# A change to a kernel

A Trainium2 kernel in Tile for eight cores. Each change is traced through the code before it is run; then its result is given, and at the end why.

## The inputs

From the reference program:

~~~python
kernel_name = 'mk_sandwich_d1_jaxref_r8_87afa9'
~~~

The reference program's inputs, by name, type and shape, before any split over the cores:

~~~text
L0_attn_x: bfloat16 [8, 1024, 128]
L0_attn_Wq: bfloat16 [128, 512]
L0_attn_Wk: bfloat16 [128, 512]
L0_attn_Wv: bfloat16 [128, 512]
L0_attn_Wa: bfloat16 [128, 512]
L0_attn_ba: bfloat16 [512]
L0_attn_Wo: bfloat16 [512, 128]
L0_attn_gamma: bfloat16 [128]
L0_attn_beta: bfloat16 [128]
L0_ffn_gate_w: bfloat16 [8, 128]
L0_ffn_w_gate: bfloat16 [8, 128, 176]
L0_ffn_w_up: bfloat16 [8, 128, 176]
L0_ffn_w_down: bfloat16 [8, 176, 128]
L0_ffn_sw_gate: bfloat16 [128, 352]
L0_ffn_sw_up: bfloat16 [128, 352]
L0_ffn_sw_down: bfloat16 [352, 128]
~~~

## The kernel

This version passes the check below.

~~~python
from contextlib import ExitStack
import concourse.bass as bass
import concourse.tile as tile
from concourse import mybir
BF = mybir.dt.bfloat16
F32 = mybir.dt.float32
FH = mybir.dt.float16
ALU = mybir.AluOpType
ACT = mybir.ActivationFunctionType
AX = mybir.AxisListType
PE = mybir.EngineType.PE
T = 1024
D = 128
DH = 64
NC = 8
E = 8
LN_EPS = 1e-5
GROUP = [list(range(8))]
ROWS = [128, 128, 96] + [128] * 11
def input_shard_spec():
    return {"L0_attn_x": (("core_a", "core_b", "hbm"), None, None)}
def kernel(tc, ins, outs):
    nc = tc.nc
    out = outs[0]
    V, S, G, P = nc.vector, nc.scalar, nc.gpsimd, nc.tensor
    def bc(ap, shape):
        return ap.broadcast_to(shape)
    with (
        tc.sbuf_pool(name="const", bufs=1) as cst,
        tc.sbuf_pool(name="work", bufs=1) as wk,
        tc.psum_pool(name="ps", bufs=1) as ps,
        ExitStack() as stack,
    ):
        wide = [stack.enter_context(tc.psum_pool(name="wide", bufs=1))]
        def big(name, dtype=F32, shape=None):
            return wide[0].tile(shape or [128, 1024], dtype, name=name, tag="big", bufs=3)
        def single(name, tag, dtype=F32, shape=None):
            return wide[0].tile(shape or [128, 512], dtype, name=name, tag=tag, bufs=3 if tag == "g" else 2)
        def small(name, dtype=F32, shape=None):
            return ps.tile(shape or [128, 512], dtype, name=name, tag="small", bufs=2)
        x = cst.tile([128, NC, D], BF, name="x")
        gam = cst.tile([128, 1], BF, name="gam")
        bet = cst.tile([128, 1], BF, name="bet")
        wz = cst.tile([128, 512], BF, name="wz")
        bap = cst.tile([128, 512], BF, name="bap")
        ws = {n: cst.tile([128, 512], BF, name=n) for n in ("Wa", "Wk", "Wq", "Wv")}
        wo = cst.tile([128, 4, 128], BF, name="wo")
        gw = cst.tile([E, D], BF, name="gw")
        wg = cst.tile([128, 14, 128], BF, name="wg")
        wu = cst.tile([128, 14, 128], BF, name="wu")
        wd = cst.tile([128, 14, 128], BF, name="wd")
        def load_inputs():
            V.memset(wz[:], 0.0)
            V.memset(bap[:], 0.0)
            xsrc = ins["L0_attn_x"][0, :, :].rearrange("(h p c) d -> p h c d", h=2, p=128)
            nc.sync.dma_start(out=x[:, 0:4, :], in_=xsrc[:, 0, :, :])
            nc.scalar.dma_start(out=x[:, 4:8, :], in_=xsrc[:, 1, :, :])
            nc.sync.dma_start(out=gam[:], in_=ins["L0_attn_gamma"][:].unsqueeze(1))
            nc.sync.dma_start(out=bet[:], in_=ins["L0_attn_beta"][:].unsqueeze(1))
            nc.sync.dma_start(out=ws["Wa"][:], in_=ins["L0_attn_Wa"][:, :])
            nc.sync.dma_start(out=bap[0:1, :], in_=ins["L0_attn_ba"][:].unsqueeze(0))
            for n in ("Wk", "Wq", "Wv"):
                nc.sync.dma_start(out=ws[n][:], in_=ins["L0_attn_" + n][:, :])
            nc.sync.dma_start(out=wo[:], in_=ins["L0_attn_Wo"][:, :].rearrange("(h p) d -> p h d", p=128))
            nc.sync.dma_start(out=gw[:], in_=ins["L0_ffn_gate_w"][:, :])
        def load_ffn():
            sd = ins["L0_ffn_sw_down"]
            ed = ins["L0_ffn_w_down"].rearrange("e f d -> f e d")
            nc.sync.dma_start(out=wd[:, 0:2, :], in_=sd[0:256, :].rearrange("(a f) d -> f a d", a=2))
            nc.sync.dma_start(out=wd[0:96, 2, :], in_=sd[256:352, :])
            nc.sync.dma_start(out=wd[:, 3:11, :], in_=ed[0:128, :, :])
            for t in range(3):
                nc.sync.dma_start(out=wd[:, 11 + t, :], in_=ins["L0_ffn_w_down"][:, 128 + 16 * t:144 + 16 * t, :])
            for w, sn, en in ((wg, "sw_gate", "w_gate"), (wu, "sw_up", "w_up")):
                s_ = ins["L0_ffn_" + sn]
                e_ = ins["L0_ffn_" + en].rearrange("e d f -> d e f")
                nc.sync.dma_start(out=w[:, 0:2, :], in_=s_[:, 0:256].rearrange("d (a f) -> d a f", a=2))
                nc.sync.dma_start(out=w[:, 2, 0:96], in_=s_[:, 256:352])
                nc.sync.dma_start(out=w[:, 3:11, :], in_=e_[:, :, 0:128])
                for t in range(3):
                    nc.sync.dma_start(out=w[:, 11 + t, :].rearrange("d (e j) -> d e j", e=E), in_=e_[:, :, 128 + 16 * t:144 + 16 * t])
        ident = cst.tile([128, 128], BF, name="ident")
        idh = cst.tile([128, 128], FH, name="idh")
        nidh = cst.tile([128, 128], FH, name="nidh")
        tri = cst.tile([128, 128], BF, name="tri")
        trc = cst.tile([128, 128], BF, name="trc")
        row0 = cst.tile([128, 128], BF, name="row0")
        ones2 = cst.tile([128, 2], BF, name="ones2")
        mhalf = cst.tile([128, 8], F32, name="mhalf")
        epsc = cst.tile([128, 1], F32, name="epsc")
        gamf = cst.tile([128, 1], F32, name="gamf")
        betf = cst.tile([128, 1], F32, name="betf")
        def constants():
            G.memset(ident[:], 0.0)
            G.affine_select(out=ident[:], in_=ident[:], compare_op=ALU.not_equal, fill=1.0, base=0,
                            pattern=[[-1, 128]], channel_multiplier=1)
            G.memset(tri[:], 1.0)
            G.affine_select(out=tri[:], in_=tri[:], compare_op=ALU.is_ge, fill=0.0, base=0,
                            pattern=[[1, 128]], channel_multiplier=-1)
            V.memset(mhalf[:], -0.5)
            V.memset(ones2[:], 0.0)
            V.memset(ones2[0:64, 0:1], 1.0)
            V.memset(ones2[64:128, 1:2], 1.0)
            V.memset(row0[:], 0.0)
            V.memset(row0[0:1, :], 1.0)
            V.memset(epsc[:], LN_EPS)
            V.tensor_copy(idh[:], ident[:])
            V.tensor_scalar(out=nidh[:], in0=ident[:], scalar1=-0.5, scalar2=None, op0=ALU.mult)
        def late_constants():
            V.tensor_scalar(out=trc[:], in0=tri[:], scalar1=-0.5, scalar2=None, op0=ALU.add)
            for hp in range(4):
                V.memset(Dg[hp][:, 0:1], 0.0)
            G.memset(wd[96:128, 2, :], 0.0)
        st = wk.tile([128, NC, 6], F32, name="st")
        mv = wk.tile([128, NC, 2], F32, name="mv")
        ve = wk.tile([128, 2, NC], F32, name="ve")
        rs = wk.tile([128, 2, NC], F32, name="rs")
        xc = wk.tile([128, NC, D], F32, name="xc")
        z = wk.tile([128, NC, D], FH, name="z")
        xa = wk.tile([128, NC, D], FH, name="xa")
        xnT = wk.tile([128, T], FH, name="xnT")
        sp = wk.tile([128, NC, 512], BF, name="sp")
        Sl = [wk.tile([128, DH, 3], FH, name=f"Sl{hp}") for hp in range(4)]
        Su = [wk.tile([128, DH, 4], FH, name=f"Su{hp}") for hp in range(4)]
        oT = wk.tile([128, 4, T], FH, name="oT")
        ss = wk.tile([128, 3, NC], F32, name="ss")
        rr = wk.tile([128, 3, NC], F32, name="rr")
        x1c = wk.tile([128, NC, D], F32, name="x1c")
        x1 = wk.tile([128, NC, D], F32, name="x1")
        hb = wk.tile([128, NC, D], FH, name="hb")
        hT = wk.tile([128, T], FH, name="hT")
        junk = wk.tile([128, 128], F32, name="junk")
        cw = wk.tile([128, NC, E], BF, name="cw")
        cT = wk.tile([E, T], BF, name="cT")
        cd = nc.dram_tensor("cdram", [E, T], BF)
        cb = wk.tile([128, E, T], BF, name="cb")
        woc = cst.tile([128, 4, 128], FH, name="woc")
        wdc = cst.tile([128, 14, 128], BF, name="wdc")
        gwT = cst.tile([128, E], BF, name="gwT")
        PIECES = [(0, 0, 4), (1, 0, 2), (1, 2, 2)]
        res = [wk.tile([128, n, D], BF, name=f"res{k}") for k, (_, _, n) in enumerate(PIECES)]
        allr = [wk.tile([128, 8, n, D], BF, name=f"allr{k}") for k, (_, _, n) in enumerate(PIECES)]
        def ln_stats(c):
            V.bn_stats(out=st[:, c, :], in_=x[:, c, :])
        def ln_rs(a, n, on_act):
            sl = slice(a, a + n)
            for c in range(a, a + n):
                V.bn_aggr(out=mv[:, c, :], in_=st[:, c, :])
            V.tensor_scalar(out=ve[:, 0, sl], in0=mv[:, sl, 1], scalar1=1.0 + LN_EPS, scalar2=LN_EPS * LN_EPS,
                            op0=ALU.mult, op1=ALU.add)
            if on_act:
                S.activation(out=ve[:, 0, sl], in_=ve[:, 0, sl], func=ACT.Ln)
                S.activation(out=rs[:, 0, sl], in_=ve[:, 0, sl], func=ACT.Exp, scale=-0.5)
            else:
                G.tensor_tensor(out=rs[:, 0, sl], in0=ve[:, 0, sl], in1=mhalf[:, 0:n], op=ALU.pow)
        def ln_z(c, eng):
            eng.tensor_scalar(out=z[:, c, :], in0=x[:, c, :], scalar1=mv[:, c, 0:1], scalar2=rs[:, 0, c:c + 1],
                              op0=ALU.subtract, op1=ALU.mult)
        zp = {}
        def ln_t(c):
            if c % 2 == 0:
                zp[c // 2] = small("zp", FH, [128, 256])
            P.transpose(zp[c // 2][:, (c % 2) * 128:(c % 2 + 1) * 128], z[:, c, :], idh[:])
        def ln_evac(h, j, on_act):
            o = xnT[:, h * 512:(h + 1) * 512].rearrange("d (p c) -> d c p", c=4)[:, 2 * j:2 * j + 2, :]
            i = zp[2 * h + j][:].rearrange("d (c p) -> d c p", c=2)
            if on_act:
                S.activation(out=o, in_=i, func=ACT.Identity, scale=gamf[:], bias=betf[:])
            else:
                V.tensor_scalar(out=o, in0=i, scalar1=gamf[:], scalar2=betf[:], op0=ALU.mult, op1=ALU.add)
        def gates(c):
            ap_ = big("aps", shape=[128, 2, 512])
            for i in range(2):
                P.matmul(ap_[:, i, :], xnT[:, (c + i) * 128:(c + i + 1) * 128], ws["Wa"][:], start=True, stop=False)
                P.matmul(ap_[:, i, :], row0[:], bap[:], start=False, stop=True)
            S.activation(out=sp[:, c:c + 2, :], in_=ap_[:], func=ACT.Softplus, scale=-1.0)
        def gates1(c):
            ap_ = big("aps", shape=[128, 512])
            P.matmul(ap_[:], xnT[:, c * 128:(c + 1) * 128], ws["Wa"][:], start=True, stop=False)
            P.matmul(ap_[:], row0[:], bap[:], start=False, stop=True)
            S.activation(out=sp[:, c, :], in_=ap_[:], func=ACT.Softplus, scale=-1.0)
        def proj_half(t, w, hp, i):
            P.matmul(t[:, i * 512:(i + 1) * 512], ws[w][:, hp * 128:(hp + 1) * 128], xnT[:, i * 512:(i + 1) * 512],
                     start=True, stop=True)
        def proj(w, hp, name):
            t = big(name)
            for i in range(2):
                proj_half(t, w, hp, i)
            return t
        sq01 = [wk.tile([128, T], BF, name=f"sq{hp}", tag="sq", bufs=4) for hp in range(2)]
        sq23 = wk.tile([128, 2, T], BF, name="sq23", tag="ek", bufs=2)
        sq = [sq01[0][:], sq01[1][:], sq23[:, 0, :], sq23[:, 1, :]]
        def ksquare(hp, kp, eng):
            kc = wk.tile([128, T], BF, name="kc", tag="ktT", bufs=2)
            V.tensor_copy(kc[:], kp[:])
            eng.tensor_tensor(out=sq[hp], in0=kc[:], in1=kc[:], op=ALU.mult)
        kc0 = wk.tile([128, T], BF, name="kc", tag="ktT", bufs=2)
        def ksquare_half(i):
            t, c = small("knh"), slice(i * 512, (i + 1) * 512)
            P.matmul(t[:], ws["Wk"][:, 0:128], xnT[:, c], start=True, stop=True)
            V.tensor_copy(kc0[:, c], t[:])
            V.tensor_tensor(out=sq01[0][:, c], in0=kc0[:, c], in1=kc0[:, c], op=ALU.mult)
        def ksquare23_mm(i):
            t = big("kn", shape=[128, 2, 512])
            for j in range(2):
                P.matmul(t[:, j, :], ws["Wk"][:, (2 + j) * 128:(3 + j) * 128], xnT[:, i * 512:(i + 1) * 512], start=True, stop=True)
            return t
        def ksquare23(i, t, on_act):
            if on_act:
                S.activation(out=sq23[:, :, i * 512:(i + 1) * 512], in_=t[:], func=ACT.Square)
            else:
                kc23[i] = wk.tile([128, 2, 512], BF, name="kc", tag="ktT", bufs=2)
                V.tensor_copy(kc23[i][:], t[:])
        kc23 = {}
        def ksquare23_mul(i):
            V.tensor_tensor(out=sq23[:, :, i * 512:(i + 1) * 512], in0=kc23[i][:], in1=kc23[i][:], op=ALU.mult)
        lnr = {}
        nps = {}
        def norms_mm(hps):
            np_ = small("nps")[:, 0:16 * len(hps)].rearrange("p (c n) -> p c n", c=NC)
            nps[hps[0]] = np_
            for j, hp in enumerate(hps):
                for c in range(NC):
                    P.matmul(np_[:, c, 2 * j:2 * j + 2], sq[hp][:, c * 128:(c + 1) * 128], ones2[:], start=True, stop=True,
                             skip_group_check=True)
        def norms_ln(hps):
            nrm = wk.tile([128, NC, 2 * len(hps)], F32, name=f"nrm{hps[0]}")
            ln = wk.tile([128, NC, 2 * len(hps)], FH, name=f"lnr{hps[0]}")
            V.tensor_scalar(out=nrm[:], in0=nps[hps[0]], scalar1=1e-24, scalar2=None, op0=ALU.max)
            S.activation(out=ln[:], in_=nrm[:], func=ACT.Ln)
            for j, hp in enumerate(hps):
                lnr[hp] = ln[:, :, 2 * j:2 * j + 2]
        qt = [wk.tile([128, T], BF, name=f"qt{hp}") for hp in range(4)]
        kt = [wk.tile([128, T], BF, name=f"kt{hp}") for hp in range(4)]
        vv = [wk.tile([128, NC, 2, DH], FH, name=f"v{hp}") for hp in range(4)]
        Dg = [wk.tile([128, NC], F32, name=f"Dg{hp}") for hp in range(4)]
        l1s, lbs, eqs, eks, kTs = {}, {}, {}, {}, {}
        def decay_sum(hp):
            l1s[hp] = big("l1")
            for c in range(NC):
                P.matmul(l1s[hp][:, c * 128:(c + 1) * 128], sp[:, c, hp * 128:(hp + 1) * 128], trc[:], start=(c % 4 == 0), stop=False,
                         skip_group_check=True)
        def norm_spread(hp, eng):
            lbs[hp] = wk.tile([128, NC, 2, DH], FH, name="lb", tag="sq", bufs=4)
            eng.tensor_copy(lbs[hp][:], bc(lnr[hp].unsqueeze(3), [128, NC, 2, DH]))
        def decay_q(hp):
            eqs[hp] = wk.tile([128, T], F32, name="eq", bufs=2)
            S.activation(out=eqs[hp][:], in_=l1s[hp][:], func=ACT.Exp, scale=-1.0)
        def decay_acc(hp):
            for c in range(NC):
                P.matmul(l1s[hp][:, c * 128:(c + 1) * 128], lbs[hp][:, c, :, :], nidh[:], start=False, stop=True,
                         skip_group_check=True)
        def decay_k(hp):
            eks[hp] = wk.tile([128, T], F32, name="ek", bufs=2)
            S.activation(out=eks[hp][:], in_=l1s[hp][:], func=ACT.Exp)
        def chunk_decay(hp):
            G.tensor_tensor(out=Dg[hp][:, 1:NC], in0=eqs[hp][:, 127:T - 128:128], in1=eqs[hp][:, 255:T:128], op=ALU.mult)
        qps = {}
        def q_mm(hp):
            qps[hp] = proj("Wq", hp, "qp")
        def q_dve(hp):
            V.tensor_tensor(out=qt[hp][:], in0=qps[hp][:], in1=eqs[hp][:], op=ALU.mult)
        kps = {}
        def k_mm(hp):
            kps[hp] = proj("Wk", hp, "kp")
        def k_dve(hp):
            V.tensor_tensor(out=kt[hp][:], in0=kps[hp][:], in1=eks[hp][:], op=ALU.mult)
        def vproj(hp):
            hs = slice(hp * 128, (hp + 1) * 128)
            vp = big("vp", shape=[128, NC, 2, DH])
            for c in range(NC):
                P.matmul(vp[:, c, :, :], xnT[:, c * 128:(c + 1) * 128], ws["Wv"][:, hs], start=True, stop=True)
            S.activation(out=vv[hp][:], in_=vp[:], func=ACT.Copy)
        tps = {}
        def ktrans(hp):
            ktrans_mm(hp)
            ktrans_copy(hp)
        def ktrans_mm(hp):
            tp = small("tp", BF, [128, NC, 128])
            for c in range(NC):
                P.transpose(tp[:, c, :], kt[hp][:, c * 128:(c + 1) * 128], ident[:])
            tps[hp] = tp
        def ktrans_copy(hp):
            tp = tps[hp]
            kTs[hp] = wk.tile([128, NC, 128], BF, name="ktT", tag="ktT", bufs=2)
            S.activation(out=kTs[hp][:], in_=tp[:], func=ACT.Copy)
        Dbs = {}
        def spread_decay(hp):
            Dbs[hp] = wk.tile([128, DH, NC - 1], F32, name="Db", bufs=4)
            G.tensor_copy(Dbs[hp][:], bc(Dg[hp][:, 0:NC - 1].unsqueeze(1), [128, DH, NC - 1]))
        ups = {}
        def states(hp):
            up = small("up", shape=[128, DH, NC - 1])
            for c in range(NC - 1):
                for e in range(2):
                    P.matmul(up[64 * e:64 * e + 64, :, c], kTs[hp][:, c, 64 * e:64 * e + 64], vv[hp][:, c, e, :],
                             start=True, stop=True, skip_group_check=True)
            ups[hp] = up
        def states_scan(hp):
            Db, up = Dbs[hp], ups[hp]
            Sh = wk.tile([128, DH, NC - 1], F32, name="Sh", bufs=2)
            V.tensor_tensor_scan(out=Sh[:].rearrange("p i c -> p (i c)"), data0=Db[:].rearrange("p i c -> p (i c)"),
                                 data1=up[:].rearrange("p i c -> p (i c)"), initial=0.0, op0=ALU.mult, op1=ALU.add)
            for t, a, b in ((Sl, 0, 3), (Su, 3, 7)):
                eng = V if hp == 3 and a == 0 else G
                eng.tensor_tensor(out=t[hp][:], in0=Sh[:, :, a:b],
                                  in1=bc(Dg[hp][:, a + 1:b + 1].unsqueeze(1), [128, DH, b - a]), op=ALU.mult)
        Ats = {}
        def scores(hp, h, pool_mask=False):
            sc = big("sc", shape=[128, 2, 4, 128])
            for i in range(4):
                c = 4 * h + i
                for e in range(2):
                    P.matmul(sc[:, e, i, :], kt[hp][64 * e:64 * e + 64, c * 128:(c + 1) * 128],
                             qt[hp][64 * e:64 * e + 64, c * 128:(c + 1) * 128], start=True, stop=True)
            At = wk.tile([128, 2, 4, 128], FH, name="At", bufs=5)
            Ats[hp, h] = At
            a8, s8 = At[:].rearrange("p e c t -> p (e c) t"), sc[:].rearrange("p e c t -> p (e c) t")
            if pool_mask:
                Af = wk.tile([128, 8, 128], F32, name="Af", tag=("ek" if hp == 2 else "eq"), bufs=2)
                S.activation(out=Af[:], in_=s8, func=ACT.Copy)
                G.affine_select(out=a8, in_=Af[:], compare_op=ALU.is_ge, fill=0.0, base=0, pattern=[[0, 8], [1, 128]],
                                channel_multiplier=-1)
            else:
                V.tensor_tensor(out=a8, in0=s8, in1=bc(tri[:].unsqueeze(1), [128, 8, 128]), op=ALU.mult)
        ops_ = {}
        def outputs(hp, h, alloc=None):
            op_, At = (alloc or small)("op", shape=[128, 4, 128]), Ats[hp, h]
            op_ = op_ if alloc else op_[:]
            ops_[hp, h] = op_
            first = [True, True]
            for i in range(4):
                c = 4 * h + i
                for e in range(2):
                    P.matmul(op_[64 * e:64 * e + 64, i, :], vv[hp][:, c, e, :], At[:, e, i, :],
                             start=first[e], stop=(c == 0), skip_group_check=True)
                    first[e] = False
            for c in range(max(1, 4 * h), 4 * h + 4):
                for e in range(2):
                    sb = Sl[hp][64 * e:64 * e + 64, :, c - 1] if c < 4 else Su[hp][64 * e:64 * e + 64, :, c - 4]
                    P.matmul(op_[64 * e:64 * e + 64, c % 4, :], sb,
                             qt[hp][64 * e:64 * e + 64, c * 128:(c + 1) * 128],
                             start=False, stop=True, skip_group_check=True)
        def out_copy(hp, h):
            S.activation(out=oT[:, hp, h * 512:(h + 1) * 512], in_=ops_[hp, h], func=ACT.Copy)
        wm = wk.tile([128, 18], F32, name="wm")
        def row_means(src, a, b, o):
            V.tensor_reduce(out=wm[:, o + a:o + b], in_=src[:, a:b, :], axis=AX.X, op=ALU.add)
        tsum = cb[:, 0:3, :].rearrange("p a t -> p (a t)")[:, 0:2304].bitcast(F32).rearrange("p (r w) -> p r w", r=18)
        def row_means_pool():
            G.tensor_tensor(out=tsum[:, 0:4, :], in0=wo[:, :, 0:64], in1=wo[:, :, 64:128], op=ALU.add)
            G.tensor_tensor(out=tsum[:, 4:18, :], in0=wd[:, :, 0:64], in1=wd[:, :, 64:128], op=ALU.add)
        def row_means_pool2():
            w = 32
            while w > 1:
                G.tensor_tensor(out=tsum[:, :, 0:w], in0=tsum[:, :, 0:w], in1=tsum[:, :, w:2 * w], op=ALU.add)
                w //= 2
            G.tensor_tensor(out=wm[:].unsqueeze(2), in0=tsum[:, :, 0:1], in1=tsum[:, :, 1:2], op=ALU.add)
        def center(dst, src, a, b, o):
            G.tensor_scalar(out=wm[:, o + a:o + b], in0=wm[:, o + a:o + b], scalar1=1.0 / D, scalar2=None, op0=ALU.mult)
            G.tensor_tensor(out=dst[:, a:b, :], in0=src[:, a:b, :], in1=bc(wm[:, o + a:o + b].unsqueeze(2), [128, b - a, 128]),
                            op=ALU.subtract)
        def residuals():
            G.tensor_scalar(out=ve[:, 1, :], in0=mv[:, :, 1], scalar1=LN_EPS, scalar2=None, op0=ALU.add)
            G.tensor_scalar(out=va[:], in0=mv[:, :, 1], scalar1=1.0 + LN_EPS, scalar2=None, op0=ALU.add)
            G.tensor_tensor(out=xc[:], in0=x[:], in1=bc(mv[:, :, 0:1], [128, NC, D]), op=ALU.subtract)
        def residual_rs():
            S.activation(out=ve[:, 1, :], in_=ve[:, 1, :], func=ACT.Ln)
            S.activation(out=rs[:, 1, :], in_=ve[:, 1, :], func=ACT.Exp, scale=-0.5)
        def residual_xa():
            G.tensor_tensor(out=xa[:], in0=xc[:], in1=bc(rs[:, 1, :].unsqueeze(2), [128, NC, D]), op=ALU.mult)
        def rsq(k, h, on_act, a=0, n=4):
            sl = slice(4 * h + a, 4 * h + a + n)
            if on_act:
                S.activation(out=ss[:, k, sl], in_=ss[:, k, sl], func=ACT.Ln, bias=epsc[:])
                S.activation(out=rr[:, k, sl], in_=ss[:, k, sl], func=ACT.Exp, scale=-0.5)
            else:
                G.tensor_scalar(out=ss[:, k, sl], in0=ss[:, k, sl], scalar1=LN_EPS, scalar2=None, op0=ALU.add)
                G.tensor_tensor(out=rr[:, k, sl], in0=ss[:, k, sl], in1=mhalf[:, 0:n], op=ALU.pow)
        def mean_sq(k, c, src):
            S.activation(out=junk[:], in_=src, func=ACT.Square, scale=float(D) ** -0.5, accum_out=ss[:, k, c:c + 1])
        rps, ms = {}, {}
        def rp(h, i):
            return rps[h, i // 2][:, i % 2, :]
        def mid_wo(h, hps, blocks=range(4)):
            for i in blocks:
                if 0 in hps and i % 2 == 0:
                    if h == 1 and i == 2:
                        rps[h, 1] = wide[0].tile([128, 2, 128], F32, name="rpb", tag="y", bufs=1)
                    else:
                        rps[h, i // 2] = (big if h == 0 else small)("rp", shape=[128, 2, 128])
                if 0 in hps:
                    P.matmul(rp(h, i), idh[:], xa[:, 4 * h + i, :], start=(i % 2 == 0), stop=False, skip_group_check=True)
            for hp in hps:
                for i in blocks:
                    P.matmul(rp(h, i), oT[:, hp, h * 512 + i:(h + 1) * 512:4], woc[:, hp, :], start=False, stop=(hp == 3),
                             skip_group_check=True)
        dots = wk.tile([128, NC], F32, name="dots")
        jd = wk.tile([128, 128], F32, name="jd")
        va = wk.tile([128, NC], F32, name="va")
        r1 = wk.tile([128, NC], F32, name="r1")
        def mid_sq(h, i):
            mean_sq(0, 4 * h + i, rp(h, i))
        def mid_dot(h, i):
            c = 4 * h + i
            V.tensor_tensor_reduce(out=jd[:], in0=rp(h, i), in1=xc[:, c, :], scale=2.0 / D, scalar=0.0,
                                   op0=ALU.mult, op1=ALU.add, accum_out=dots[:, c:c + 1])
        def mid_sums(h, p=0, q=4):
            for a, b in ((0, 2), (1, 3), (2, 0), (3, 1))[p:q]:
                mid_sq(h, a)
                mid_dot(h, b)
        def mid_q(h, eng):
            sl = slice(4 * h, 4 * h + 4)
            if eng is V:
                V.scalar_tensor_tensor(out=dots[:, sl], in0=rr[:, 0, sl], scalar=-LN_EPS, in1=dots[:, sl], op0=ALU.mult, op1=ALU.add)
                mid_x1(h, 0)
                V.tensor_tensor(out=dots[:, sl], in0=dots[:, sl], in1=rr[:, 0, sl], op=ALU.mult)
                mid_x1(h, 1)
                V.tensor_tensor(out=dots[:, sl], in0=dots[:, sl], in1=va[:, sl], op=ALU.add)
                S.activation(out=ss[:, 1, sl], in_=dots[:, sl], func=ACT.Ln)
                S.activation(out=rr[:, 1, sl], in_=ss[:, 1, sl], func=ACT.Exp, scale=-0.5)
                mid_x1(h, 2)
                mid_x1(h, 3)
            else:
                G.tensor_scalar(out=r1[:, sl], in0=rr[:, 0, sl], scalar1=-LN_EPS, scalar2=None, op0=ALU.mult)
                G.tensor_tensor(out=dots[:, sl], in0=r1[:, sl], in1=dots[:, sl], op=ALU.add)
                G.tensor_tensor(out=dots[:, sl], in0=dots[:, sl], in1=rr[:, 0, sl], op=ALU.mult)
                G.tensor_tensor(out=dots[:, sl], in0=dots[:, sl], in1=va[:, sl], op=ALU.add)
                G.tensor_tensor(out=rr[:, 1, sl], in0=dots[:, sl], in1=mhalf[:, 0:4], op=ALU.pow)
        def mid_x1(h, i):
            c = 4 * h + i
            V.scalar_tensor_tensor(out=x1c[:, c, :], in0=rp(h, i), scalar=rr[:, 0, c:c + 1], in1=xc[:, c, :],
                                   op0=ALU.mult, op1=ALU.add)
        hps_ = {}
        def mid_hb(h, i, on_act):
            c = 4 * h + i
            if on_act:
                S.activation(out=hb[:, c, :], in_=x1c[:, c, :], func=ACT.Copy, scale=rr[:, 1, c:c + 1])
            else:
                V.tensor_scalar(out=hb[:, c, :], in0=x1c[:, c, :], scalar1=rr[:, 1, c:c + 1], scalar2=None, op0=ALU.mult)
        def mid_t(h, i):
            if h not in hps_:
                hps_[h] = small("hp", FH, [128, 512])
            P.transpose(hps_[h][:, i * 128:(i + 1) * 128], hb[:, 4 * h + i, :], idh[:])
        def mid_ht(h, on_act):
            if on_act:
                S.activation(out=hT[:, h * 512:(h + 1) * 512], in_=hps_[h][:], func=ACT.Copy)
            else:
                V.tensor_copy(hT[:, h * 512:(h + 1) * 512], hps_[h][:])
        def mid_res(h):
            sl = slice(4 * h, 4 * h + 4)
            G.tensor_tensor(out=x1[:, sl, :], in0=x1c[:, sl, :], in1=bc(mv[:, sl, 0:1], [128, 4, D]), op=ALU.add)
        def mid_logits(h):
            ms[h] = small("lp")
            lp = ms[h][:, 0:32].rearrange("p (c e) -> p c e", c=4)
            for i in range(4):
                P.matmul(lp[:, i, :], hT[:, h * 512 + i * 128:h * 512 + (i + 1) * 128], gwT[:], start=True, stop=True,
                         skip_group_check=True)
        us, mks, xes = {}, {}, {}
        def new_xe(h, e):
            xes[h, e] = wk.tile([128, 512], BF, name="xe", bufs=10)
            return xes[h, e]
        def mid_route(h):
            sl = slice(4 * h, 4 * h + 4)
            lp = ms[h][:, 0:32].rearrange("p (c e) -> p c e", c=4)
            m8 = wk.tile([128, 4, 8], F32, name=f"m8_{h}")
            for i in range(4):
                V.max(out=m8[:, i, :], in_=lp[:, i, :])
            sm = wk.tile([128, 4, 1], F32, name=f"sm{h}")
            u = wk.tile([128, 4, E], F32, name=f"u{h}")
            mk = wk.tile([128, 4, E], F32, name=f"mk{h}")
            V.tensor_tensor(out=sm[:], in0=m8[:, :, 0:1], in1=m8[:, :, 1:2], op=ALU.add)
            V.scalar_tensor_tensor(out=u[:], in0=lp, scalar=-2.0, in1=bc(sm[:], [128, 4, E]), op0=ALU.mult, op1=ALU.add)
            V.tensor_tensor(out=mk[:], in0=lp, in1=bc(m8[:, :, 1:2], [128, 4, E]), op=ALU.is_ge)
            V.tensor_scalar(out=mk[:], in0=mk[:], scalar1=1.25, scalar2=None, op0=ALU.mult)
            us[h], mks[h] = u, mk
        def mid_route2(h):
            sl = slice(4 * h, 4 * h + 4)
            u, mk = us[h], mks[h]
            S.activation(out=u[:], in_=u[:], func=ACT.Tanh, scale=-0.5)
            V.scalar_tensor_tensor(out=cw[:, sl, :], in0=u[:], scalar=1.0, in1=mk[:], op0=ALU.add, op1=ALU.mult)
        def spread_cw(h, e):
            t = single("cbp", "u" if e == 1 else "g", shape=[128, 4, 128])
            for i in range(4):
                P.matmul(t[:, i, :], bc(cw[:, 4 * h + i, e:e + 1], [128, 128]), ident[:], start=True, stop=True)
            return t
        def copy_cw(h, e, t):
            S.activation(out=cb[:, e, h * 512:(h + 1) * 512].rearrange("p (i t) -> p i t", i=4), in_=t[:], func=ACT.Copy)
        def scale_x_direct(h, e, t):
            V.tensor_tensor(out=new_xe(h, e)[:].rearrange("p (i t) -> p i t", i=4),
                            in0=hT[:, h * 512:(h + 1) * 512].rearrange("p (i t) -> p i t", i=4), in1=t[:], op=ALU.mult)
        cbp = {}
        def mid_cast(h, on_act, parts):
            ts = slice(h * 512, (h + 1) * 512)
            cp = ms[h][0:E, 128:384].bitcast(BF)
            for i in range(4):
                P.transpose(cp[:, i * 128:(i + 1) * 128], cw[:, 4 * h + i, :], ident[:])
            if on_act:
                S.activation(out=cT[:, ts], in_=cp, func=ACT.Copy)
            else:
                V.tensor_copy(cT[:, ts], cp)
            nc.sync.dma_start(out=cd[:, ts], in_=cT[:, ts])
            for a, b in parts:
                if a is None:
                    cbp[h] = wk.tile([128, 512], BF, name="cbp", bufs=2)
                    nc.sync.dma_start(out=cbp[h][:], in_=cd[:, ts].unsqueeze(1).broadcast_to([E, 16, 512]))
                else:
                    nc.sync.dma_start(out=cb[:, a:b, ts], in_=cd[a:b, ts].unsqueeze(0).broadcast_to([128, b - a, 512]))
        yps, hhs = {}, {}
        def ffn_begin(h):
            if h == 0:
                yps[0] = small("yp", shape=[128, 4, 128])
        def yp(h, i):
            return yps[0][:, i, :] if h == 0 else yps[1][i // 2][:, i % 2, :]
        def res_at(h, i):
            return res[0][:, i, :] if h == 0 else res[1 + i // 2][:, i % 2, :]
        def scale_x(h, e, eng):
            ts = slice(h * 512, (h + 1) * 512)
            eng.tensor_tensor(out=new_xe(h, e)[:], in0=hT[:, ts], in1=cb[:, e, ts], op=ALU.mult)
        def ffn_gate(h, f, a=0, w=512, mid=None):
            ts = slice(h * 512 + a, h * 512 + a + w)
            n = ROWS[f]
            sg = wk.tile([128, 512], BF, name="sgp" if f >= 11 else "sg", bufs=3 if f >= 11 else 5)
            g = single("g", "g")
            P.matmul(g[0:n, 0:w], wg[:, f, 0:n], hT[:, ts], start=True, stop=True)
            if mid:
                mid()
            S.activation(out=sg[0:n, 0:w], in_=g[0:n, 0:w], func=ACT.Silu)
            return sg
        def scale_g(sg, h):
            G.tensor_tensor(out=sg[:], in0=sg[:], in1=cbp[h][:], op=ALU.mult)
        def ffn_lin(h, f, a=0, w=512):
            ts = slice(h * 512 + a, h * 512 + a + w)
            n = ROWS[f]
            u = single("u", "g" if h == 1 and f in (8, 10) else "u")
            x_ = xes[h, f - 3][:, a:a + w] if 3 <= f < 11 else hT[:, ts]
            P.matmul(u[0:n, 0:w], wu[:, f, 0:n], x_, start=True, stop=True)
            return u
        def ffn_mul(h, f, sg, u, a=0, w=512):
            n = ROWS[f]
            hh = wk.tile([128, 512], BF, name="hh", bufs=4)
            if h == 1 and (f >= 11 or f >= 7 and a == 0):
                ub = wk.tile([128, 512], BF, name="ub", bufs=2)
                S.activation(out=ub[:, 0:w], in_=u[:, 0:w], func=ACT.Copy)
                u = ub
            V.tensor_tensor(out=hh[0:n, 0:w], in0=u[0:n, 0:w], in1=sg[0:n, 0:w], op=ALU.mult)
            hhs[h, f, a] = hh
        def ffn_up(h, f, a=0, w=512):
            sg = ffn_gate(h, f, a, w)
            ffn_mul(h, f, sg, ffn_lin(h, f, a, w), a, w)
        def ffn_down(h, f, a=0, w=512):
            n = ROWS[f]
            for i in range(w // 128):
                P.matmul(yp(h, a // 128 + i), hhs[h, f, a][0:n, i * 128:(i + 1) * 128], wdc[0:n, f, :],
                         start=(f == 0 and (i == 0 or (h == 1 and i == 2))), stop=(f == (13 if h == 0 else 10)), skip_group_check=True)
        def ffn_ss(h, i):
            mean_sq(2, 4 * h + i, yp(h, i))
        def ffn_res(h, i):
            c = 4 * h + i
            V.scalar_tensor_tensor(out=res_at(h, i), in0=yp(h, i), scalar=rr[:, 2, c:c + 1], in1=x1[:, c, :],
                                   op0=ALU.mult, op1=ALU.add)
        with tc.manual_schedule():
            load_inputs()
            S.preload_act_table_set("natural_log_exp_and_others")
            constants()
            sink = big("sink")
            def warm(n):
                for _ in range(n):
                    P.matmul(sink[:, 0:512], wz[:, 0:128], wz[:], start=True, stop=True)
            warm(9)
            for c in range(4):
                ln_stats(c)
            ln_rs(0, 4, True)
            S.preload_act_table_set("softplus")
            ln_stats(4)
            ln_stats(5)
            for c in range(4):
                ln_z(c, V)
                ln_t(c)
            V.tensor_copy(gamf[:], gam[:])
            V.tensor_copy(betf[:], bet[:])
            ln_evac(0, 0, False)
            ln_evac(0, 1, True)
            warm(3)
            ln_rs(4, 2, False)
            ln_stats(6)
            ln_stats(7)
            ln_rs(6, 2, False)
            gates(0)
            for c in (4, 5):
                ln_z(c, V)
                ln_t(c)
            gates(2)
            for c in (6, 7):
                ln_z(c, V)
                ln_t(c)
            ln_evac(1, 0, False)
            ln_evac(1, 1, False)
            kp0 = ksquare23_mm(0)
            ksquare23(0, kp0, False)
            ksquare_half(0)
            late_constants()
            residuals()
            load_ffn()
            row_means_pool()
            gates1(4)
            gates1(5)
            ksquare_half(1)
            gates1(6)
            gates1(7)
            kn1 = proj("Wk", 1, "kn")
            decay_sum(0)
            norms_mm([0])
            kp1 = ksquare23_mm(1)
            gt = small("gt", BF, [128, E])
            P.transpose(gt[:], gw[:], ident[0:E, 0:E])
            S.preload_act_table_set("natural_log_exp_and_others")
            norms_ln([0])
            norm_spread(0, G)
            decay_q(0)
            ksquare(1, kn1, V)
            ksquare23(1, kp1, True)
            q_mm(0)
            norms_mm([1])
            q_dve(0)
            decay_acc(0)
            decay_k(0)
            norms_ln([1])
            norm_spread(1, G)
            ksquare23_mul(0)
            V.tensor_copy(gwT[:], gt[:])
            k_mm(0)
            k_dve(0)
            decay_sum(1)
            decay_q(1)
            chunk_decay(0)
            spread_decay(0)
            chunk_decay(1)
            vproj(0)
            decay_acc(1)
            decay_k(1)
            q_mm(1)
            ktrans_mm(0)
            q_dve(1)
            k_mm(1)
            norms_mm([2, 3])
            norms_ln([2, 3])
            norm_spread(2, G)
            norm_spread(3, G)
            spread_decay(1)
            row_means_pool2()
            ktrans_copy(0)
            k_dve(1)
            scores(0, 0)
            for i in range(1, 4):
                if i < 3:
                    decay_sum(i + 1)
                    decay_q(i + 1)
                    chunk_decay(i + 1)
                if i == 1:
                    residual_rs()
                if i == 3:
                    vproj(3)
                    ktrans(3)
                    scores(3, 0)
                states(i - 1)
                states_scan(i - 1)
                if i < 3:
                    vproj(i)
                    decay_acc(i + 1)
                    decay_k(i + 1)
                    q_mm(i + 1)
                    q_dve(i + 1)
                    k_mm(i + 1)
                if i == 3:
                    scores(1, 1, True)
                    states(3)
                    states_scan(3)
                    scores(2, 1, True)
                    mid_wo(0, [0])
                if i >= 2:
                    outputs(i - 2, 0)
                    out_copy(i - 2, 0)
                if i < 3:
                    spread_decay(i + 1)
                if i == 1:
                    residual_xa()
                if i == 2:
                    center(woc, wo, 0, 4, 0)
                if i < 3:
                    ktrans(i)
                    k_dve(i + 1)
                    scores(i, 0)
            scores(0, 1)
            outputs(2, 0)
            out_copy(2, 0)
            outputs(3, 0)
            out_copy(3, 0)
            scores(3, 1)
            mid_wo(0, [1, 2, 3])
            for a in (0, 2):
                mid_sq(0, a)
                mid_sq(0, a + 1)
                mid_dot(0, a)
                mid_dot(0, a + 1)
            rsq(0, 0, True)
            outputs(0, 1)
            out_copy(0, 1)
            outputs(1, 1)
            out_copy(1, 1)
            op21 = big("op", shape=[128, 4, 128])
            outputs(2, 1, lambda name, shape: op21[:])
            mid_q(0, V)
            out_copy(2, 1)
            outputs(3, 1)
            out_copy(3, 1)
            S.preload_act_table_set("silu_and_others")
            hps_[0] = small("hp", FH, [128, 512])
            def warm_t(n):
                for _ in range(n):
                    P.transpose(hps_[0][:, 384:512], idh[:], idh[:])
            warm_t(10)
            for i in range(4):
                mid_hb(0, i, False)
                mid_t(0, i)
            mid_ht(0, False)
            mid_res(0)
            center(wdc, wd, 0, 5, 4)
            center(wdc, wd, 5, 14, 4)
            mid_logits(0)
            stack.close()
            wide[0] = stack.enter_context(tc.psum_pool(name="ffn", bufs=1, reuse_waits="tile"))
            ffn_begin(0)
            sg = ffn_gate(0, 0)
            u = ffn_lin(0, 0)
            mid_route(0)
            mid_route2(0)
            ffn_mul(0, 0, sg, u)
            ffn_up(0, 1)
            mid_wo(1, [0, 1, 2, 3], (2, 3))
            mid_cast(0, True, [(4, 5), (5, 6), (6, 8), (None, None)])
            t0, t1 = spread_cw(0, 0), spread_cw(0, 1)
            scale_x_direct(0, 0, t0)
            scale_x_direct(0, 1, t1)
            ffn_up(0, 2)
            t2 = spread_cw(0, 2)
            copy_cw(0, 2, t2)
            sg = ffn_gate(0, 3)
            u = ffn_lin(0, 3)
            t3 = spread_cw(0, 3)
            copy_cw(0, 3, t3)
            scale_x(0, 2, V)
            scale_x(0, 3, G)
            ffn_mul(0, 3, sg, u)
            mid_wo(1, [0, 1, 2, 3], (0, 1))
            mid_sums(1, 0, 2)
            ffn_down(0, 0)
            tiles = [(0, f, 0, 512) for f in (0, 1, 2, 3, 4, 5, 6, 7, 8, 11, 9, 12, 10, 13)]
            tiles += [(1, f, 0, 512) for f in (0, 1, 2, 3, 4, 5, 6, 11, 12, 13)]
            tiles += [(1, f, a, 256) for a in (0, 256) for f in (7, 8, 9, 10)]
            todo, gated = {}, {}
            def at(n, fn, *args):
                todo.setdefault(n, []).append((fn, args))
            mids = {8: [(mid_route2, (1,))]}
            at(2, scale_x, 0, 4, V)
            at(1, mid_sums, 1, 2, 4)
            at(1, rsq, 0, 1, False)
            at(1, mid_q, 1, G)
            at(2, scale_x, 0, 5, V)
            for i in range(4):
                at(3 + i // 2, mid_x1, 1, i)
                at(5 + i // 2, mid_hb, 1, i, True)
            at(7, mid_logits, 1)
            at(7, mid_route, 1)
            at(8, mid_res, 1)
            at(9, mid_cast, 1, True, [(2, 4), (None, None), (4, 8)])
            def direct1(e):
                scale_x_direct(1, e, spread_cw(1, e))
            def gate_packed(h, f):
                gated[h, f, 0, 512] = ffn_gate(h, f)
            def gate_wide(h, f):
                sg = ffn_gate(h, f)
                for a in (0, 256):
                    gated[h, f, a, 256] = sg[:, a:a + 256]
            for f in range(7, 11):
                at(11 + f, gate_wide, 1, f)
            def scale_packed(h, f):
                scale_g(gated[h, f, 0, 512], h)
            at(9, direct1, 0)
            at(12, gate_packed, 1, 11)
            at(10, direct1, 1)
            at(15, gate_packed, 1, 12)
            at(16, gate_packed, 1, 13)
            at(16, scale_packed, 1, 12)
            at(16, scale_packed, 1, 13)
            at(16, scale_x, 1, 7, G)
            for n, f in ((3, 11), (4, 12), (7, 13)):
                at(n, gate_packed, 0, f)
                at(n, scale_packed, 0, f)
                if f == 11:
                    at(3, scale_x, 0, 6, G)
                    at(4, scale_x, 0, 7, G)
            at(14, scale_x, 1, 2, V)
            at(14, scale_x, 1, 3, G)
            for e, n in ((4, 18), (5, 19), (6, 20)):
                at(n, scale_x, 1, e, V)
            for i in range(4):
                at(14, ffn_ss, 0, i)
                at(17, ffn_res, 0, i)
            at(14, rsq, 2, 0, False)
            at(14, scale_packed, 1, 11)
            for i in range(2):
                at(28 + i, ffn_ss, 1, i)
                at(30, ffn_res, 1, i)
            at(29, rsq, 2, 1, False, 0, 2)
            last = len(tiles) - 1
            lins = {}
            def mid_h1(n):
                lins[tiles[n + 2]] = ffn_lin(*tiles[n + 2])
                for i in range(4):
                    mid_t(1, i)
                mid_ht(1, True)
            for n in range(1, last + 1):
                if n == 7:
                    gated[tiles[10]] = ffn_gate(*tiles[10], mid=lambda: mid_h1(n))
                elif n + 3 <= last and tiles[n + 3][3] == 512 and tiles[n + 3] not in gated:
                    gated[tiles[n + 3]] = ffn_gate(*tiles[n + 3])
                for m in [n + 2] if n < 20 else [n + 2, n + 3] if n == 20 else [n + 3]:
                    if not 4 <= m <= last:
                        continue
                    t = tiles[m]
                    u = lins.get(t) or ffn_lin(*t)
                    for fn, args in mids.get(n, []):
                        fn(*args)
                    ffn_mul(t[0], t[1], gated[t], u, *t[2:])
                if n == 13:
                    yps[1] = [small("yp1", shape=[128, 2, 128]), wide[0].tile([128, 2, 128], F32, name="yp2", tag="y", bufs=1)]
                ffn_down(*tiles[n])
                for fn, args in todo.get(n, []):
                    fn(*args)
            for i in (2, 3):
                ffn_ss(1, i)
            rsq(2, 1, False, 2, 2)
            for i in (2, 3):
                ffn_res(1, i)
        with tc.collective(replica_groups=GROUP, shared_outs=[a[:] for a in allr], sems=len(PIECES)) as cc:
            for k in range(len(PIECES)):
                inc = cc.remote_dma_broadcast_einops(allr[k][:], res[k][:], remote_sem=cc.sems[k], repeat="R p c d -> S p R c d")
                cc.wait_inc(cc.sems[k], inc, acquire=[allr[k][:]])
        for k, (h, a, n) in enumerate(PIECES):
            dst = out[:, h * 512:(h + 1) * 512, :].rearrange("r (p c) d -> p r c d", c=4)
            for q in range(2):
                (nc.sync, nc.scalar if k == len(PIECES) - 1 else nc.sync)[q].dma_start(out=dst[:, 4 * q:4 * q + 4, a:a + n, :], in_=allr[k][:, 4 * q:4 * q + 4, :, :])
~~~

## The check

Each version is built for the chip and then run in the instruction-level simulator with its race detector on. The run must end, and the outputs must be finite and agree with the reference within bounds. A version can fail by a data race, a semaphore race, a deadlock, NaN or inf, wrong values, a read of memory that it has not written, or a refusal by the build. The simulator fills memory that was never written with NaN and refuses most reads of bytes that still belong to an earlier tile. Tile gives a tile its slot at its first write; tiles of one tag take their slots in the order in which the code first writes them, while other ready work may be reordered; a deadlock over slots is found when the kernel is built.

## Change 1, to the kernel above

~~~diff
--- before.py
+++ after.py
@@ -1,6 +1,8 @@
 from contextlib import ExitStack
 import concourse.bass as bass
 import concourse.tile as tile
+from concourse.libnrt import PhysicalAddress, logical_to_physical_core_id
+from concourse.replica_groups import get_dma_mask_from_physical
 from concourse import mybir
 BF = mybir.dt.bfloat16
 F32 = mybir.dt.float32
@@ -845,8 +847,18 @@
                 ffn_res(1, i)
         with tc.collective(replica_groups=GROUP, shared_outs=[a[:] for a in allr], sems=len(PIECES)) as cc:
             for k in range(len(PIECES)):
-                inc = cc.remote_dma_broadcast_einops(allr[k][:], res[k][:], remote_sem=cc.sems[k], repeat="R p c d -> S p R c d")
-                cc.wait_inc(cc.sems[k], inc, acquire=[allr[k][:]])
+                pass
+            for arm in tc.SwitchCoreId([mybir.EngineType.Pool]):
+                base, rank = arm.logical - arm.logical % 8, arm.logical % 8
+                phys = [logical_to_physical_core_id(base + r, arm.node_id_4) for r in range(8)]
+                root = PhysicalAddress.from_phys(phys[0], node_id=arm.node_id_4)
+                masks = [get_dma_mask_from_physical(p, phys[0]) or 0xFFFF for p in phys]
+                for k in range(len(PIECES)):
+                    cc.remote_dma(allr[k][:, rank, :, :], res[k][:], remote_sem=cc.sems[k], pid=root.pnc, routing_id=root.rid,
+                                  dma_engine_mask=masks[rank])
+                if rank == 0:
+                    for k in range(len(PIECES)):
+                        cc.wait_inc(cc.sems[k], sum(bin(m).count("1") for m in masks), acquire=[allr[k][:]])
         for k, (h, a, n) in enumerate(PIECES):
             dst = out[:, h * 512:(h + 1) * 512, :].rearrange("r (p c) d -> p r c d", c=4)
             for q in range(2):
~~~

### Trace

1. The diff by hunk.
   - Imports: `PhysicalAddress`, `logical_to_physical_core_id` and `get_dma_mask_from_physical` are added. No memory is touched.
   - Inside `tc.collective`: the loop with `cc.remote_dma_broadcast_einops` and `cc.wait_inc` becomes `pass`. That touches `allr[0..2]`, `res[0..2]` and `cc.sems[0..2]`.
   - New `tc.SwitchCoreId([mybir.EngineType.Pool])`: one arm per core, with `base`, `rank`, `phys`, `root` and `masks`.
   - In each arm, three `cc.remote_dma` calls go from `res[k]` to `allr[k][:, rank, :, :]` with `pid=root.pnc, routing_id=root.rid`.
   - Under `if rank == 0`: three `cc.wait_inc` calls with `sum(bin(m).count("1") for m in masks)`.
   - The output loop after the collective is unchanged: on every core it reads `allr[k]` and writes `out`.

2. Shapes of the new transfers. `PIECES = [(0,0,4),(1,0,2),(1,2,2)]`. `res[0]` is [128,4,128] bf16, 1024 B per partition; `res[1]` and `res[2]` are 512 B. `allr[0]` is [128,8,4,128], 8 KiB per partition; the others are 4 KiB. The slice `allr[0][:, rank, :, :]` is [128,4,128], equal to `res[0]`. For rank 0 it covers bytes 0..1023 of the tile, for rank 3 bytes 3072..4095, for rank 7 bytes 7168..8191. The eight slices are disjoint and fill the tile once. For k=1 the slices are 512 B and again fill 4096 B. Source and destination are both SBUF and both bf16, so no cast is asked for. Shape and bounds close.

3. Are the sources complete when sent? `res_at(h, i)` maps h=0 to `res[0][:, i, :]` and h=1 to `res[1 + i // 2][:, i % 2, :]`. `ffn_res(0, i)` runs for i=0..3 at step 17, `ffn_res(1, 0)` and `ffn_res(1, 1)` at step 30, and `ffn_res(1, 2)` and `ffn_res(1, 3)` after the loop. All eight blocks are written before the collective in code order, and the remote DMA names `res[k][:]` as its operand, so Tile sees the dependency. This part holds.

4. Which core receives? Within one group, logical ids 0..7 give `base = 0` and `rank = 0..7`. `phys[0]` is the physical id of logical 0, and `root` is built from `phys[0]` in every arm, not from the arm's own core. Arm 0 therefore writes slot 0 on core 0, arm 3 writes slot 3 on core 0, and arm 7 writes slot 7 on core 0. No arm names `phys[1]` to `phys[7]` as a destination. The removed call used `repeat="R p c d -> S p R c d"`, a broadcast in which each source row R reached every destination S. The new form is a gather onto one core.

5. Semaphore values on core 0. For each k, eight senders post on `cc.sems[k]`. `masks[r]` has one bit per engine used by sender r, and a zero or None mask becomes 0xFFFF, 16 bits. The awaited value is the sum of the popcounts: 128 if all masks are full, less otherwise. Would each sender post one per engine in its mask? The Trainium skill's DMA page says each participating engine's last descriptor posts a strongly ordered +1, and that HWDGE has the sequencer fill in 16 − k. How `cc.remote_dma` posts under a mask is not printed. The old code used the returned `inc`; this one computes its own. The sum is consistent with one post per masked engine, but no line proves it. No failure can be drawn from it.

6. Are the three semaphores kept apart? k=0 uses `cc.sems[0]`, k=1 `cc.sems[1]`, k=2 `cc.sems[2]`. Each has one total, awaited only when all eight senders have posted, so increments for one piece cannot satisfy another's wait. Because the full total is required, arrival order among senders does not matter.

7. Could core 0 hang? Its arm first issues its own three sends and then waits, and no other arm holds a `wait_inc`. Cores 1..7 execute no `wait_inc` at all. With the sum of step 5 right, no cycle is visible.

8. The removed waits. The old code ran `cc.wait_inc(cc.sems[k], inc, acquire=[allr[k][:]])` on all eight cores for all three pieces. Now only arm 0 has it. On cores 1..7 no wait covers `allr`, and by step 4 nothing arrives there either.

9. Who else writes `allr` on cores 1..7? Its names occur in the declaration, `allr = [wk.tile([128, 8, n, D], BF, name=f"allr{k}") ...]`, in `shared_outs`, in the arms and in the final loop. There is no memset, and not even the core's own rows are copied locally: core 3's rows go to core 0's slot 3. Pool `wk` has `bufs=1` and each `allr{k}` name is its own tag, so no earlier tile's slot is shared. Those bytes are untouched memory on seven cores, which the simulator holds as NaN.

10. Who reads them? `for k, (h, a, n) in enumerate(PIECES)` lies outside the switch and outside any rank test. On core 5, for k=0 and q=0, `nc.sync` sends `allr[0][:, 0:4, :, :]` to `dst[:, 0:4, 0:4, :]`; q=1 sends rows 4..7; k=2, q=1 does the same from `nc.scalar`. All of core 5's `out` comes from these DMAs. A DMA copy moves the NaN pattern into the output unchanged.

11. Could `out` on cores 1..7 be irrelevant? No printed line limits the comparison to core 0. The check says the outputs must be finite, and the prior kernel gave every core the full result. If only core 0's output were compared, steps 2, 3 and 6 would let it through. That remains the one route to a pass.

12. Weighing. The unproved semaphore total of step 5 is only a possibility. The unwritten `allr` on seven of eight cores is certain on every schedule, and the final DMAs carry it into `out`. Its root is a read of never-written memory; because such memory is NaN and a DMA merely copies it, the expected symptom is non-finite output on cores 1..7. The forecast is a failure by NaN, with a never-written-read report as the close alternative.

Verdict before the run: it produces NaN or inf (chance of passing: 27 in 100).

### Result

The version read memory that it had not written, or went out of bounds.

~~~text
concourse.bass_interp.WorkerFailure: Worker process crashed during simulation: 3 (exit code 1), 5 (exit code 1), 7 (exit code 1)
Worker 3 raised RuntimeError: Attempt to read data for sbuf tensor allr2_167 (id: 67) accessed memory that's uninitialized
(The other workers' errors are in this exception's `raised`, and on stderr.)
~~~

## Trying a fix

Steps 4, 9 and 10 found it: workers 3, 5 and 7 crashed, and worker 3's uninitialized `allr2_167` (id 67) is piece k=2. The repair tried here delivers all eight slices to every core and announces each receiver's own total; limiting output to core 0 would leave seven `out` buffers unwritten.

~~~diff
--- before.py
+++ after.py
@@ -852,12 +852,12 @@
                 base, rank = arm.logical - arm.logical % 8, arm.logical % 8
                 phys = [logical_to_physical_core_id(base + r, arm.node_id_4) for r in range(8)]
-                root = PhysicalAddress.from_phys(phys[0], node_id=arm.node_id_4)
-                masks = [get_dma_mask_from_physical(p, phys[0]) or 0xFFFF for p in phys]
+                peers = [PhysicalAddress.from_phys(p, node_id=arm.node_id_4) for p in phys]
+                masks = [get_dma_mask_from_physical(p, phys[rank]) or 0xFFFF for p in phys]
                 for k in range(len(PIECES)):
-                    cc.remote_dma(allr[k][:, rank, :, :], res[k][:], remote_sem=cc.sems[k], pid=root.pnc, routing_id=root.rid,
-                                  dma_engine_mask=masks[rank])
-                if rank == 0:
-                    for k in range(len(PIECES)):
-                        cc.wait_inc(cc.sems[k], sum(bin(m).count("1") for m in masks), acquire=[allr[k][:]])
+                    for p, peer in zip(phys, peers):
+                        cc.remote_dma(allr[k][:, rank, :, :], res[k][:], remote_sem=cc.sems[k], pid=peer.pnc, routing_id=peer.rid,
+                                      dma_engine_mask=get_dma_mask_from_physical(phys[rank], p) or 0xFFFF)
+                for k in range(len(PIECES)):
+                    cc.wait_inc(cc.sems[k], sum(bin(m).count("1") for m in masks), acquire=[allr[k][:]])
         for k, (h, a, n) in enumerate(PIECES):
             dst = out[:, h * 512:(h + 1) * 512, :].rearrange("r (p c) d -> p r c d", c=4)
~~~

Every core now receives eight disjoint slices per piece, and its reads of `allr` wait for the mask total of its own eight senders. Each arm issues 24 sends instead of three. The main risk is a count that differs from the popcount, or arms whose totals differ so that the join pads some cores beyond what arrives. A route between two non-root cores may also be refused. These risks leave a pass more likely than not. Chance of passing: 66 in 100.

The patched version passed the check.

The run confirms that every core's `allr` is written before it is read and that the popcount totals are met; the patched version was not run on a chip. It does not prove the per-pair masks or the per-core totals separately. Two points of the try need correction. The reads of `allr` after the join wait for the largest total over the arms, not for each core's own total. The join pads the smaller totals up to that one, so differing totals would not by themselves leave a core waiting. The patch cures the fault. It keeps the explicit `cc.remote_dma` calls and gives up the single root: 24 sends per arm replace three, and all arms announce waits.

## Why change 1 failed

The rule is the check's: a DMA copy's read of SBUF that nothing has written is refused, and a count orders a read but writes no byte. Before the change, the push with `repeat="R p c d -> S p R c d"` filled `allr` on all eight cores. On a chip (not run) the store would likely just copy stale bytes to `out` on cores 1 to 7.

The trace in hindsight. The cause was reached, in steps 4, 9 and 10, but the predicted symptom was not what came. Step 10's "A DMA copy moves the NaN pattern into the output unchanged" is false: the read itself was refused, so step 12's "failure by NaN" never occurred. Step 7's "then waits" is false: `wait_inc` executes nothing by default. Step 8's "On cores 1..7 no wait covers `allr`" is false: after the join those cores wait for the largest total over the arms, and the join pads their counts up to it, so they go on to the read although nothing arrived. Step 11's "steps 2, 3 and 6 would let it through" is false: the unwritten read on cores other than 0 ends the run whichever outputs are compared. The recounts of step 2 hold: slices of 1024 B and 512 B, eight of them filling 8 KiB and 4 KiB. So does step 5's 128 posts for full masks, as a popcount. The patched version awaits the same kind of sum on every core, and its run ended, so in the simulator those totals are reached.

To carry over. When a broadcast is replaced by pushes to one root core, list for every other core who writes the receive buffer before any unconditional read after the switch; a padded wait count writes nothing, and the simulator refuses the read itself.
